# A change to a kernel

A Trainium2 kernel in Tile for eight cores. Each change is traced through the code before it is run; then its result is given, and at the end why.

## The inputs

From the reference program:

~~~python
kernel_name = 'mk_metaformer_d1_conv_nchw256_r4_a75ec5'
_drawn_inputs = setup_float32
def setup_float32(seed: int=0):
    np.random.seed(seed)
    _w = jnp.asarray
    def _rec_inputs():
        import jax
        import jax.numpy as jnp
        _gk = jax.random.key(0)
        x = 7.22e-05 + 1 * jax.random.normal(jax.random.fold_in(_gk, 1), (8, 64, 16, 16), jnp.float32)
        return x
    x = _rec_inputs()
    def _L0_conv_setup():
        import jax, jax.numpy as jnp
        import numpy as np
        key = jax.random.key(0)
        ks = jax.random.split(key, 7)
        B, C, H, W = (8, 64, 16, 16)
        Ck, Cv, Co = (32, 32, 64)
        s = lambda fan_in: 1.0 / np.sqrt(fan_in)
        return {'x': jax.random.normal(ks[0], (B, C, H, W), dtype=jnp.float32), 'w_kq': jax.random.normal(ks[1], (Ck, C), dtype=jnp.float32) * s(C), 'b_kq': jax.random.normal(ks[2], (Ck,), dtype=jnp.float32) * s(C), 'w_v': jax.random.normal(ks[3], (Cv, C), dtype=jnp.float32) * s(C), 'b_v': jax.random.normal(ks[4], (Cv,), dtype=jnp.float32) * s(C), 'w_o': jax.random.normal(ks[5], (Co, Cv), dtype=jnp.float32) * s(Cv), 'b_o': jax.random.normal(ks[6], (Co,), dtype=jnp.float32) * s(Cv)}
    _L0_conv_all = _L0_conv_setup()
    _L0_conv_in = {k: v for k, v in _L0_conv_all.items() if k in ('w_kq', 'b_kq', 'w_v', 'b_v', 'w_o', 'b_o')}
    del _L0_conv_all
    def _L0_ffn_setup():
        import jax, jax.numpy as jnp
        import numpy as np
        N_EXPERTS = 8
        TOP_K = 2
        key = jax.random.key(0)
        ks = jax.random.split(key, 5)
        B, T, C, E, H = (8, 512, 64, 8, 682)
        scale = 1.0 / np.sqrt(C)
        return {'x': jax.random.normal(ks[0], (B, T, C), dtype=jnp.float32), 'router_w': jax.random.normal(ks[1], (E, C), dtype=jnp.float32) * scale, 'w1': jax.random.normal(ks[2], (E, H, C), dtype=jnp.float32) * scale, 'w2': jax.random.normal(ks[3], (E, C, H), dtype=jnp.float32) * (1.0 / np.sqrt(H)), 'w3': jax.random.normal(ks[4], (E, H, C), dtype=jnp.float32) * scale}
    _L0_ffn_all = _L0_ffn_setup()
    _L0_ffn_in = {k: v for k, v in _L0_ffn_all.items() if k in ('router_w', 'w1', 'w2', 'w3')}
    del _L0_ffn_all
    return {'x': x, 'L0_conv_w_kq': _L0_conv_in['w_kq'], 'L0_conv_b_kq': _L0_conv_in['b_kq'], 'L0_conv_w_v': _L0_conv_in['w_v'], 'L0_conv_b_v': _L0_conv_in['b_v'], 'L0_conv_w_o': _L0_conv_in['w_o'], 'L0_conv_b_o': _L0_conv_in['b_o'], 'L0_ffn_router_w': _L0_ffn_in['router_w'], 'L0_ffn_w1': _L0_ffn_in['w1'], 'L0_ffn_w2': _L0_ffn_in['w2'], 'L0_ffn_w3': _L0_ffn_in['w3']}
def setup_float32(seed=0):
    import zlib
    import numpy as np
    out = dict(_drawn_inputs(seed))
    spreads = {}
    factors = {'L0_conv_b_kq': 4.796}
    for name, (base, spread) in spreads.items():
        noise = np.random.default_rng([zlib.crc32(name.encode()), seed]).standard_normal(out[name].shape)
        drawn = base * np.exp(spread * noise) if base else spread * noise
        out[name] = jnp.asarray(drawn.astype(out[name].dtype))
    for name, factor in factors.items():
        out[name] = (out[name] * factor).astype(out[name].dtype)
    return out
def setup_inputs():
    return {k: jnp.asarray(v).astype(jnp.bfloat16) for k, v in setup_float32(0).items()}
~~~

## The kernel

This version passes the check below.

~~~python
import concourse.tile as tile
from concourse import mybir
from concourse.masks import make_identity
F32 = mybir.dt.float32
BF = mybir.dt.bfloat16
ACT = mybir.ActivationFunctionType
OP = mybir.AluOpType
AX = mybir.AxisListType
NP = 4
NJ = 11
def input_shard_spec():
    return {"x": (("core_a", "core_b", "hbm"), None, None, None)}
def kernel(tc, ins, outs):
    nc = tc.nc
    ins = {k: v[tuple(slice(None) for _ in v.shape)] for k, v in ins.items()}
    x = ins["x"].rearrange("b c h w -> (b c) (h w)")
    out = outs[0][:, :, :, :]
    with tc.sbuf_pool(name="sb", bufs=1) as sb:
        _body(tc, nc, sb, ins, x, out)
def _body(tc, nc, sb, ins, x, out):
    w1, w3, w2 = ins["L0_ffn_w1"], ins["L0_ffn_w3"], ins["L0_ffn_w2"]
    xs = sb.tile([64, 256], BF, name="xs")
    nc.sync.dma_start(out=xs[:], in_=x)
    wkq = sb.tile([32, 64], BF, name="wkq")
    nc.scalar.dma_start(out=wkq[:], in_=ins["L0_conv_w_kq"])
    wv = sb.tile([32, 64], BF, name="wv")
    wo = sb.tile([64, 32], BF, name="wo")
    bkq = sb.tile([32, 1], BF, name="bkq")
    bv = sb.tile([32, 1], BF, name="bv")
    bo = sb.tile([1, 64], BF, name="bo")
    rw = sb.tile([8, 64], BF, name="rw")
    nc.scalar.dma_start(out=wo[:], in_=ins["L0_conv_w_o"])
    nc.scalar.dma_start(out=wv[:], in_=ins["L0_conv_w_v"])
    nc.gpsimd.dma_start(out=bkq[:], in_=ins["L0_conv_b_kq"].unsqueeze(1))
    nc.gpsimd.dma_start(out=bv[:], in_=ins["L0_conv_b_v"].unsqueeze(1))
    nc.gpsimd.dma_start(out=bo[:], in_=ins["L0_conv_b_o"].unsqueeze(0))
    nc.gpsimd.dma_start(out=rw[:], in_=ins["L0_ffn_router_w"])
    wn = sb.tile([128, 2, NP, NJ, 64], BF, name="wn")
    n2 = sb.tile([128, 4, 704], BF, name="n2")
    nc.vector.memset(wn[:, :, :, 10, :], 0.0)
    nc.vector.memset(n2[:, :, 682:704], 0.0)
    for pg in range(2):
        for s, w in enumerate((w1, w3)):
            for h in range(2):
                src = w.rearrange("(P h) r c -> h P r c", h=2)[h][2 * pg : 2 * pg + 2]
                nc.sync.dma_start(
                    out=wn[64 * h : 64 * h + 64, s, 2 * pg : 2 * pg + 2, 0:10, :],
                    in_=src[:, 0:640, :].rearrange("P (p j) c -> p P j c", p=64),
                )
        src = w2[4 * pg : 4 * pg + 4].rearrange("e c r -> c e r")
        nc.sync.dma_start(out=n2[64 * pg : 64 * pg + 64, :, 0:682], in_=src)
    for s, w in enumerate((w1, w3)):
        for h in range(2):
            src = w.rearrange("(P h) r c -> h P r c", h=2)[h]
            nc.scalar.dma_start(
                out=wn[64 * h : 64 * h + 42, s, :, 10, :],
                in_=src[:, 640:682, :].rearrange("P p c -> p P c"),
            )
    nc.scalar.preload_act_table_set("natural_log_exp_and_others")
    ident = sb.tile([128, 128], BF, name="ident")
    make_identity(nc, ident[:])
    cen = sb.tile([64, 64], BF, name="cen")
    nc.gpsimd.tensor_scalar(cen[:], ident[0:64, 0:64], -1.0 / 64, None, op0=OP.add)
    ones = sb.tile([128, 128], BF, name="ones")
    nc.gpsimd.memset(ones[:], 1.0)
    mean64 = sb.tile([64, 32], BF, name="mean64")
    nc.gpsimd.memset(mean64[:], 1.0 / 64)
    eps6 = sb.tile([128, 1], F32, name="eps6")
    nc.gpsimd.memset(eps6[:], 1e-6)
    eps5 = sb.tile([128, 1], F32, name="eps5")
    nc.gpsimd.memset(eps5[:], 1e-5)
    sel = sb.tile([8, 8, 128], BF, name="sel")
    nc.gpsimd.memset(sel[:], 1.0)
    nc.gpsimd.affine_select(
        out=sel[:], in_=sel[:], pattern=[[1, 8], [0, 128]], compare_op=OP.is_equal, fill=0.0, base=0, channel_multiplier=-1
    )
    wT = sb.tile([128, 2, NP, 6, 128], BF, name="wT")
    w2T = sb.tile([128, NP, NJ, 64], BF, name="w2T")
    hs = sb.tile([128, NP * NJ, 256], BF, name="hs")
    hm = sb.tile([128, NP * NJ, 256], BF, name="hm")
    with tc.psum_pool(name="ps1", bufs=1) as ps1:
        def pa(shape, dtype=F32):
            return ps1.tile(shape, dtype, name="pa", tag="a", bufs=5)
        p_xc = pa([64, 256])
        nc.tensor.matmul(p_xc[:], lhsT=cen[:], rhs=xs[:])
        sq = sb.tile([64, 256], BF, name="sq")
        nc.scalar.activation(sq[:], p_xc[:], ACT.Square)
        xc = sb.tile([64, 256], BF, name="xc")
        nc.vector.tensor_copy(xc[:], p_xc[:])
        p_w = pa([64, 256], BF)
        nc.tensor.transpose(p_w[:, 0:32], wkq[:], ident[0:32, 0:32])
        nc.tensor.transpose(p_w[0:32, 32:96], wo[:], ident[0:64, 0:64])
        nc.tensor.transpose(p_w[:, 96:104], rw[:], ident[0:8, 0:8])
        wkqT = sb.tile([64, 32], BF, name="wkqT")
        nc.vector.tensor_copy(wkqT[:], p_w[:, 0:32])
        woT = sb.tile([32, 64], BF, name="woT")
        nc.vector.tensor_copy(woT[:], p_w[0:32, 32:96])
        rwT = sb.tile([64, 8], BF, name="rwT")
        nc.vector.tensor_copy(rwT[:], p_w[:, 96:104])
        p_var = pa([32, 256])
        nc.tensor.matmul(p_var[:], lhsT=mean64[:], rhs=sq[:])
        p_kq = pa([32, 256])
        nc.tensor.matmul(p_kq[:], lhsT=wkqT[:], rhs=xc[:])
        lr = sb.tile([32, 256], F32, name="lr")
        nc.scalar.activation(lr[:], p_var[:], ACT.Ln, bias=eps6[0:32, :])
        r = sb.tile([32, 256], F32, name="r")
        nc.scalar.activation(r[:], lr[:], ACT.Exp, scale=-0.5)
        t0 = sb.tile([32, 256], BF, name="t0")
        nc.vector.tensor_tensor(t0[:], p_kq[:], r[:], op=OP.mult)
        tb = sb.tile([32, 256], BF, name="tb")
        bkq32 = sb.tile([32, 1], F32, name="bkq32")
        nc.vector.tensor_copy(bkq32[:], bkq[:])
        nc.vector.tensor_scalar(tb[:], t0[:], bkq32[:], None, op0=OP.add)
        p_small = pa([128, 512])
        for i in range(2):
            nc.tensor.matmul(p_small[:, i : i + 1], lhsT=sq[:, 128 * i : 128 * i + 128], rhs=mean64[:, 0:1])
        lrT = sb.tile([128, 2], F32, name="lrT")
        nc.scalar.activation(lrT[:], p_small[:, 0:2], ACT.Ln, bias=eps6[:])
        rT = sb.tile([128, 2], F32, name="rT")
        nc.scalar.activation(rT[:], lrT[:], ACT.Exp, scale=-0.5)
        p_v = pa([128, 512])
        nc.tensor.matmul(p_v[0:64, 0:64], lhsT=wv[:], rhs=woT[:])
        wvoT = sb.tile([64, 64], BF, name="wvoT")
        nc.vector.tensor_copy(wvoT[:], p_v[0:64, 0:64])
        bvb = sb.tile([32, 128], BF, name="bvb")
        nc.vector.tensor_copy(bvb[:], bv[:].to_broadcast([32, 128]))
        nc.tensor.matmul(p_v[:, 64:128], lhsT=bvb[:], rhs=woT[:], start=True, stop=False)
        nc.tensor.matmul(p_v[:, 64:128], lhsT=ones[0:1, :], rhs=bo[:], start=False, stop=True)
        p_xT = pa([128, 2, 64], BF)
        for i in range(2):
            nc.tensor.transpose(p_xT[:, i, :], xs[:, 128 * i : 128 * i + 128], ident[0:64, 0:64])
        bb = sb.tile([128, 64], F32, name="bb")
        nc.scalar.copy(bb[:], p_v[:, 64:128])
        xTb = sb.tile([128, 2, 64], F32, name="xTb")
        for i in range(2):
            nc.vector.tensor_tensor(xTb[:, i, :], p_xT[:, i, :], bb[:], op=OP.add)
        p_vv = pa([128, 2, 64])
        vT = sb.tile([128, 2, 64], BF, name="vT")
        for i in range(2):
            nc.tensor.matmul(p_vv[:, i, :], lhsT=xc[:, 128 * i : 128 * i + 128], rhs=wvoT[:])
            nc.scalar.activation(vT[:, i, :], p_vv[:, i, :], ACT.Copy, scale=rT[:, i : i + 1])
        nmx = sb.tile([128, 2], F32, name="nmx")
        zz = sb.tile([128, 2], F32, name="zz")
        rz = sb.tile([128, 2], F32, name="rz")
        et = sb.tile([128, 2, 256], BF, name="et")
        eT = sb.tile([128, 2, 256], BF, name="eT")
        t32 = sb.tile([128, 2, 64], F32, name="t32")
        st = sb.tile([128, 2, 6], F32, name="st")
        mv = sb.tile([128, 2, 2], F32, name="mv")
        p_s = pa([128, 2, 256])
        for i in range(2):
            nc.tensor.matmul(p_s[:, i, :], lhsT=tb[:, 128 * i : 128 * i + 128], rhs=t0[:])
        for i in range(2):
            nc.vector.tensor_reduce(nmx[:, i : i + 1], p_s[:, i, :], axis=AX.X, op=OP.max, negate=True)
            nc.scalar.activation(et[:, i, :], p_s[:, i, :], ACT.Exp, bias=nmx[:, i : i + 1], accum_out=zz[:, i : i + 1])
        for i in range(2):
            nc.vector.reciprocal(rz[:, i : i + 1], zz[:, i : i + 1])
            p_eT = pa([128, 2, 128], BF)
            for j in range(2):
                nc.tensor.transpose(p_eT[:, j, :], et[:, i, 128 * j : 128 * j + 128], ident[:])
            nc.vector.tensor_copy(eT[:, i, :], p_eT[:].rearrange("p a b -> p (a b)"))
            p_o = pa([128, 64])
            for j in range(2):
                nc.tensor.matmul(
                    p_o[:], lhsT=eT[:, i, 128 * j : 128 * j + 128], rhs=vT[:, j, :], start=(j == 0), stop=(j == 1)
                )
            nc.vector.scalar_tensor_tensor(t32[:, i, :], p_o[:], rz[:, i : i + 1], xTb[:, i, :], op0=OP.mult, op1=OP.add)
            nc.vector.bn_stats(st[:, i, :], t32[:, i, :])
            nc.vector.bn_aggr(mv[:, i, :], st[:, i, :])
        lr2 = sb.tile([128, 2], F32, name="lr2")
        nc.scalar.activation(lr2[:], mv[:, :, 1], ACT.Ln, bias=eps5[:])
        rs = sb.tile([128, 2], F32, name="rs")
        nc.scalar.activation(rs[:], lr2[:], ACT.Exp, scale=-0.5)
        nc.scalar.preload_act_table_set("silu_and_others")
        tn = sb.tile([128, 2, 64], F32, name="tn")
        tnd = sb.tile([128, 2, 2, 64], BF, name="tnd")
        for i in range(2):
            nc.vector.tensor_scalar(
                tn[:, i, :], t32[:, i, :], mv[:, i, 0:1], rs[:, i : i + 1], op0=OP.subtract, op1=OP.mult
            )
        nc.vector.tensor_copy(tnd[:], tn[:].unsqueeze(2).to_broadcast([128, 2, 2, 64]))
        lo = sb.tile([128, 2, 64], BF, name="lo")
        nc.gpsimd.tensor_tensor(lo[:], tn[:], tnd[:, :, 0, :], op=OP.subtract)
        p_t = pa([128, 512], BF)
        for i in range(2):
            nc.tensor.transpose(p_t[:, 128 * i : 128 * i + 128], tnd[:, i, :, :], ident[:])
        tnT = sb.tile([128, 256], BF, name="tnT")
        nc.vector.tensor_copy(tnT[:], p_t[:, 0:256])
        for i in range(2):
            nc.tensor.transpose(p_t[0:64, 256 + 128 * i : 384 + 128 * i], lo[:, i, :], ident[:])
        loT = sb.tile([64, 256], BF, name="loT")
        nc.vector.tensor_copy(loT[:], p_t[0:64, 256:512])
        thi = sb.tile([128, 2, 64], BF, name="thi")
        tlo = sb.tile([128, 2, 64], BF, name="tlo")
        nc.gpsimd.tensor_copy(thi[:], t32[:])
        nc.gpsimd.tensor_tensor(tlo[:], t32[:], thi[:], op=OP.subtract)
        p_l = pa([128, 2, 8])
        for i in range(2):
            nc.tensor.matmul(p_l[:, i, :], lhsT=tnT[0:64, 128 * i : 128 * i + 128], rhs=rwT[:], start=True, stop=False)
            nc.tensor.matmul(p_l[:, i, :], lhsT=loT[:, 128 * i : 128 * i + 128], rhs=rwT[:], start=False, stop=True)
        top = sb.tile([128, 2, 8], F32, name="top")
        for i in range(2):
            nc.vector.max(top[:, i, :], p_l[:, i, :])
        d = sb.tile([128, 2, 8], F32, name="d")
        nc.vector.tensor_tensor(d[:], p_l[:], top[:, :, 0:1].to_broadcast([128, 2, 8]), op=OP.subtract)
        msk = sb.tile([128, 2, 8], F32, name="msk")
        nc.vector.tensor_tensor(msk[:], p_l[:], top[:, :, 1:2].to_broadcast([128, 2, 8]), op=OP.is_ge)
        th = sb.tile([128, 2, 8], F32, name="th")
        nc.scalar.activation(th[:], d[:], ACT.Tanh, scale=0.5)
        den = sb.tile([128, 2, 8], F32, name="den")
        nc.vector.tensor_scalar(den[:], th[:], -1.0, 1.0, op0=OP.mult, op1=OP.add)
        nc.vector.reciprocal(den[:], den[:])
        ee = sb.tile([128, 2, 2, 8], F32, name="ee")
        nc.vector.scalar_tensor_tensor(ee[:, 0], th[:], 1.0, den[:], op0=OP.add, op1=OP.mult)
        nc.vector.tensor_tensor(ee[:, 1], ee[:, 0], msk[:], op=OP.mult)
        sums = sb.tile([128, 2, 2], F32, name="sums")
        nc.vector.tensor_reduce(sums[:], ee[:], axis=AX.X, op=OP.add)
        S = sb.tile([128, 2], F32, name="S")
        nc.vector.scalar_tensor_tensor(S[:], sums[:, 0], 1e-9, sums[:, 1], op0=OP.mult, op1=OP.add)
        nc.vector.reciprocal(S[:], S[:])
        g = sb.tile([128, 2, 8], BF, name="g")
        nc.vector.tensor_tensor(g[:], ee[:, 1], S[:].unsqueeze(2).to_broadcast([128, 2, 8]), op=OP.mult)
        p_g = pa([8, 256], BF)
        for i in range(2):
            nc.tensor.transpose(p_g[:, 128 * i : 128 * i + 128], g[:, i, :], ident[:])
        gT = sb.tile([8, 256], BF, name="gT")
        nc.vector.tensor_copy(gT[:], p_g[:])
        ev = [0]
        def evac(dst, src):
            eng = nc.scalar.copy if ev[0] % 2 == 0 else nc.vector.tensor_copy
            eng(dst, src)
            ev[0] += 1
        for P in range(NP):
            for s in range(2):
                pw = ps1.tile([128, 6, 128], BF, name="pw", tag="w", bufs=3)
                for m in range(5):
                    nc.tensor.transpose(
                        pw[:, m, :], wn[:, s, P, 2 * m : 2 * m + 2, :].rearrange("p a c -> p (a c)"), ident[:]
                    )
                hp = slice(64 * (P % 2), 64 * (P % 2) + 64)
                nc.tensor.transpose(pw[hp, 5, :], wn[:, s, P, 10, :], ident[:])
                evac(wT[:, s, P, 0:5, :], pw[:, 0:5, :])
                evac(wT[hp, s, P, 5, :], pw[hp, 5, :])
            pg, pp = P // 2, P % 2
            rows = slice(64 * pg, 64 * pg + 64)
            pw = ps1.tile([128, NJ, 64], BF, name="pw2", tag="w", bufs=3)
            for j in range(NJ):
                for e in range(2):
                    st_ = n2[rows, 2 * pp + e, j:640:10] if j < 10 else n2[rows, 2 * pp + e, 640:704]
                    nc.tensor.transpose(pw[64 * e : 64 * e + 64, j, :], st_, ident[rows, rows])
            evac(w2T[:, P, :, :], pw[:])
    gx = sb.tile([128, 8, 256], BF, name="gx")
    with tc.psum_pool(name="ps2", bufs=1, reuse_waits="tile") as ps2:
        for q in range(4):
            pG = ps2.tile([128, 2, 256], F32, name="pG", tag="m", bufs=3)
            for e in range(2):
                nc.tensor.matmul(pG[:, e, :], lhsT=sel[:, 2 * q + e, :], rhs=gT[:])
            nc.vector.tensor_tensor(
                gx[:, 2 * q : 2 * q + 2, :], pG[:], tnT[:].unsqueeze(1).to_broadcast([128, 2, 256]), op=OP.mult
            )
        units = [[], []]
        for P in range(NP):
            for h in range(2):
                units[h] += [(P, j) for j in range(h, 10, 2)]
            units[P % 2].append((P, 10))
        p_y = ps2.tile([128, 128], F32, name="p_y", tag="y")
        for i in range(2):
            o = p_y[64 * i : 64 * i + 64, :]
            nc.tensor.matmul(o, lhsT=thi[:, i, :], rhs=ident[:], start=True, stop=False)
            nc.tensor.matmul(o, lhsT=tlo[:, i, :], rhs=ident[:], start=False, stop=False)
        n = NP * NJ
        for k in range(n // 4):
            p1 = ps2.tile([128, 4, 256], F32, name="p1", tag="h1", bufs=2)
            grp = [(h, units[h][2 * k + a]) for h in range(2) for a in range(2)]
            for a in (0, 2, 1, 3):
                h, (P, j) = grp[a]
                rows = slice(64 * h, 64 * h + 64)
                nc.tensor.matmul(p1[:, a, :], lhsT=wT[rows, 0, P, j // 2, :], rhs=tnT[rows, :])
            nc.scalar.activation(hs[:, 4 * k : 4 * k + 4, :], p1[:], ACT.Silu)
            for v in range(2):
                p3 = ps2.tile([128, 2, 256], F32, name="p3", tag="m", bufs=3)
                for a in range(2):
                    h, (P, j) = grp[2 * v + a]
                    rows = slice(64 * h, 64 * h + 64)
                    for e in range(2):
                        nc.tensor.matmul(
                            p3[64 * e : 64 * e + 64, a, :],
                            lhsT=wT[rows, 1, P, j // 2, 64 * e : 64 * e + 64],
                            rhs=gx[rows, 2 * P + e, :],
                        )
                v0 = 4 * k + 2 * v
                nc.vector.tensor_tensor(hm[:, v0 : v0 + 2, :], p3[:], hs[:, v0 : v0 + 2, :], op=OP.mult)
                for a in range(2):
                    h, (P, j) = grp[2 * v + a]
                    for i in range(2):
                        nc.tensor.matmul(
                            p_y[64 * i : 64 * i + 64, :],
                            lhsT=w2T[:, P, j, :],
                            rhs=hm[:, v0 + a, 128 * i : 128 * i + 128],
                            start=False,
                            stop=(v0 + a == n - 1),
                        )
        yo = sb.tile([128, 128], BF, name="yo")
        nc.vector.tensor_copy(yo[:], p_y[:])
    every = sb.tile([128, 8, 128], BF, name="every")
    with tc.collective(replica_groups=[list(range(8))], shared_outs=[every[:]], sems=1) as cc:
        (recv,) = cc.sems
        inc = cc.remote_dma_broadcast_einops(every[:], yo[:], remote_sem=recv, repeat="R p f -> S p R f")
        cc.wait_inc(recv, inc, acquire=[every[:]])
    o4 = out.rearrange("r c h w -> c r (h w)")
    for i, eng in enumerate((nc.sync, nc.scalar)):
        eng.dma_start(out=o4[:, :, 128 * i : 128 * i + 128], in_=every[64 * i : 64 * i + 64, :, :])
~~~

## The check

Each version is built for the chip and then run in the instruction-level simulator with its race detector on. The run must end, and the outputs must be finite and agree with the reference within bounds. A version can fail by a data race, a semaphore race, a deadlock, NaN or inf, wrong values, a read of memory that it has not written, or a refusal by the build. The simulator fills memory that was never written with NaN and refuses most reads of bytes that still belong to an earlier tile. Tile gives a tile its slot at its first write; tiles of one tag take their slots in the order in which the code first writes them, while other ready work may be reordered; a deadlock over slots is found when the kernel is built. The race detector takes semaphore waits and drains, with what follows from them, as order. Queue order serves between TensorE's matmuls and transposes, except in the row-tile case below; on another engine it does not order a compute instruction's write after an earlier compute instruction's read, whatever the distance. It also counts as data races, when nothing orders them, two engines on one PSUM bank and 32-partition quadrant, reads included; two matmuls from different row tiles of one tiling mode into one bank and quadrant; and two Pool instructions in which different Q7 cores both read or both write the same 16 partitions, the cores being counted from each operand's start partition. A wait on an engine's compute instruction covers its earlier compute instructions. Most reads of SBUF or PSUM bytes last written under another tensor's name are refused, padding included.

## Change 1, to the kernel above

~~~diff
--- before.py
+++ after.py
@@ -1,171 +1,221 @@
-import concourse.tile as tile
 from concourse import mybir
-from concourse.masks import make_identity
 F32 = mybir.dt.float32
 BF = mybir.dt.bfloat16
 ACT = mybir.ActivationFunctionType
 OP = mybir.AluOpType
 AX = mybir.AxisListType
-NP = 4
-NJ = 11
+ENG = mybir.EngineType
+NE = 8
+NM = 5
+MAIN = 640
+REM = 42
+CORES = ("core_a", "core_b", "hbm")
 def input_shard_spec():
-    return {"x": (("core_a", "core_b", "hbm"), None, None, None)}
+    return {
+        "x": (CORES, None, None, None),
+        "L0_ffn_w1": (CORES, None, None),
+        "L0_ffn_w2": (CORES, None, None),
+        "L0_ffn_w3": (CORES, None, None),
+    }
 def kernel(tc, ins, outs):
     nc = tc.nc
     ins = {k: v[tuple(slice(None) for _ in v.shape)] for k, v in ins.items()}
-    x = ins["x"].rearrange("b c h w -> (b c) (h w)")
     out = outs[0][:, :, :, :]
     with tc.sbuf_pool(name="sb", bufs=1) as sb:
-        _body(tc, nc, sb, ins, x, out)
-def _body(tc, nc, sb, ins, x, out):
-    w1, w3, w2 = ins["L0_ffn_w1"], ins["L0_ffn_w3"], ins["L0_ffn_w2"]
+        wall = [
+            sb.tile([128, NE, 384], BF, name="w13a"),
+            sb.tile([128, NE, 320], BF, name="w13b"),
+            sb.tile([128, NE, 384], BF, name="w2all"),
+        ]
+        every = sb.tile([128, NE, 128], BF, name="every")
+        with tc.collective(
+            replica_groups=[list(range(8))], shared_outs=[w[:] for w in wall] + [every[:]], sems=4
+        ) as cc:
+            with tc.manual_schedule(engines={ENG.PE, ENG.Activation, ENG.DVE, ENG.SP}):
+                _body(tc, nc, sb, ins, out, cc, wall, every)
+def _body(tc, nc, sb, ins, out, cc, wall, every):
+    x = ins["x"].rearrange("b c h w -> (b c) (h w)")
+    w1, w3, w2 = (ins["L0_ffn_" + k].rearrange("e r c -> (e r) c") for k in ("w1", "w3", "w2"))
+    def bcast(k, dst, src):
+        inc = cc.remote_dma_broadcast_einops(dst[:], src, remote_sem=cc.sems[k], repeat="R p f -> S p R f")
+        cc.wait_inc(cc.sems[k], inc, acquire=[dst[:]])
+    ident = sb.tile([128, 128], BF, name="ident")
+    nc.vector.memset(ident[:], 1.0)
+    nc.gpsimd.affine_select(
+        out=ident[:], in_=ident[:], pattern=[[-1, 128]], compare_op=OP.is_equal, fill=0.0, base=0, channel_multiplier=1
+    )
     xs = sb.tile([64, 256], BF, name="xs")
-    nc.sync.dma_start(out=xs[:], in_=x)
     wkq = sb.tile([32, 64], BF, name="wkq")
-    nc.scalar.dma_start(out=wkq[:], in_=ins["L0_conv_w_kq"])
     wv = sb.tile([32, 64], BF, name="wv")
     wo = sb.tile([64, 32], BF, name="wo")
     bkq = sb.tile([32, 1], BF, name="bkq")
     bv = sb.tile([32, 1], BF, name="bv")
     bo = sb.tile([1, 64], BF, name="bo")
     rw = sb.tile([8, 64], BF, name="rw")
-    nc.scalar.dma_start(out=wo[:], in_=ins["L0_conv_w_o"])
-    nc.scalar.dma_start(out=wv[:], in_=ins["L0_conv_w_v"])
+    w13n = [sb.tile([128, NM * 64], BF, name=f"wn{s}") for s in range(2)]
+    w13r = [sb.tile([64, 64], BF, name=f"wr{s}") for s in range(2)]
+    n2 = sb.tile([64, 704], BF, name="n2")
+    for s in range(2):
+        nc.vector.memset(w13r[s][:], 0.0)
+    nc.vector.memset(n2[:, 682:704], 0.0)
+    nc.sync.dma_start(out=xs[:], in_=x)
+    nc.scalar.dma_start(out=wkq[:], in_=ins["L0_conv_w_kq"])
     nc.gpsimd.dma_start(out=bkq[:], in_=ins["L0_conv_b_kq"].unsqueeze(1))
+    for s, w in enumerate((w1, w3)):
+        nc.sync.dma_start(out=w13n[s][:], in_=w[0:MAIN].rearrange("(p m) c -> p (m c)", p=128))
+    for s, w in enumerate((w1, w3)):
+        nc.sync.dma_start(out=w13r[s][0:REM, :], in_=w[MAIN:682])
+    nc.sync.dma_start(out=n2[:, 0:682], in_=w2)
+    nc.gpsimd.dma_start(out=wo[:], in_=ins["L0_conv_w_o"])
+    nc.gpsimd.dma_start(out=wv[:], in_=ins["L0_conv_w_v"])
     nc.gpsimd.dma_start(out=bv[:], in_=ins["L0_conv_b_v"].unsqueeze(1))
     nc.gpsimd.dma_start(out=bo[:], in_=ins["L0_conv_b_o"].unsqueeze(0))
     nc.gpsimd.dma_start(out=rw[:], in_=ins["L0_ffn_router_w"])
-    wn = sb.tile([128, 2, NP, NJ, 64], BF, name="wn")
-    n2 = sb.tile([128, 4, 704], BF, name="n2")
-    nc.vector.memset(wn[:, :, :, 10, :], 0.0)
-    nc.vector.memset(n2[:, :, 682:704], 0.0)
-    for pg in range(2):
-        for s, w in enumerate((w1, w3)):
-            for h in range(2):
-                src = w.rearrange("(P h) r c -> h P r c", h=2)[h][2 * pg : 2 * pg + 2]
-                nc.sync.dma_start(
-                    out=wn[64 * h : 64 * h + 64, s, 2 * pg : 2 * pg + 2, 0:10, :],
-                    in_=src[:, 0:640, :].rearrange("P (p j) c -> p P j c", p=64),
-                )
-        src = w2[4 * pg : 4 * pg + 4].rearrange("e c r -> c e r")
-        nc.sync.dma_start(out=n2[64 * pg : 64 * pg + 64, :, 0:682], in_=src)
-    for s, w in enumerate((w1, w3)):
-        for h in range(2):
-            src = w.rearrange("(P h) r c -> h P r c", h=2)[h]
-            nc.scalar.dma_start(
-                out=wn[64 * h : 64 * h + 42, s, :, 10, :],
-                in_=src[:, 640:682, :].rearrange("P p c -> p P c"),
-            )
     nc.scalar.preload_act_table_set("natural_log_exp_and_others")
-    ident = sb.tile([128, 128], BF, name="ident")
-    make_identity(nc, ident[:])
+    mean64 = sb.tile([64, 32], BF, name="mean64")
+    nc.vector.memset(mean64[:], 1.0 / 64)
+    eps6 = sb.tile([128, 1], F32, name="eps6")
+    nc.vector.memset(eps6[:], 1e-6)
+    eps5 = sb.tile([128, 1], F32, name="eps5")
+    nc.vector.memset(eps5[:], 1e-5)
+    ones = sb.tile([1, 128], BF, name="ones")
+    nc.vector.memset(ones[:], 1.0)
+    sel = sb.tile([8, 8, 64], BF, name="sel")
+    nc.vector.memset(sel[:], 1.0)
+    nc.gpsimd.affine_select(
+        out=sel[:], in_=sel[:], pattern=[[1, 8], [0, 64]], compare_op=OP.is_equal, fill=0.0, base=0, channel_multiplier=-1
+    )
     cen = sb.tile([64, 64], BF, name="cen")
-    nc.gpsimd.tensor_scalar(cen[:], ident[0:64, 0:64], -1.0 / 64, None, op0=OP.add)
-    ones = sb.tile([128, 128], BF, name="ones")
-    nc.gpsimd.memset(ones[:], 1.0)
-    mean64 = sb.tile([64, 32], BF, name="mean64")
-    nc.gpsimd.memset(mean64[:], 1.0 / 64)
-    eps6 = sb.tile([128, 1], F32, name="eps6")
-    nc.gpsimd.memset(eps6[:], 1e-6)
-    eps5 = sb.tile([128, 1], F32, name="eps5")
-    nc.gpsimd.memset(eps5[:], 1e-5)
-    sel = sb.tile([8, 8, 128], BF, name="sel")
-    nc.gpsimd.memset(sel[:], 1.0)
-    nc.gpsimd.affine_select(
-        out=sel[:], in_=sel[:], pattern=[[1, 8], [0, 128]], compare_op=OP.is_equal, fill=0.0, base=0, channel_multiplier=-1
-    )
-    wT = sb.tile([128, 2, NP, 6, 128], BF, name="wT")
-    w2T = sb.tile([128, NP, NJ, 64], BF, name="w2T")
-    hs = sb.tile([128, NP * NJ, 256], BF, name="hs")
-    hm = sb.tile([128, NP * NJ, 256], BF, name="hm")
+    nc.vector.tensor_scalar(cen[:], ident[0:64, 0:64], -1.0 / 64, None, op0=OP.add)
+    wloc = [sb.tile([128, 384], BF, name="l0"), sb.tile([128, 320], BF, name="l1"), sb.tile([128, 384], BF, name="l2")]
     with tc.psum_pool(name="ps1", bufs=1) as ps1:
         def pa(shape, dtype=F32):
-            return ps1.tile(shape, dtype, name="pa", tag="a", bufs=5)
+            return ps1.tile(shape, dtype, name="pa", tag="a", bufs=8)
         p_xc = pa([64, 256])
         nc.tensor.matmul(p_xc[:], lhsT=cen[:], rhs=xs[:])
+        p_xc2 = pa([64, 256])
+        nc.tensor.matmul(p_xc2[:], lhsT=cen[:], rhs=xs[:])
         sq = sb.tile([64, 256], BF, name="sq")
         nc.scalar.activation(sq[:], p_xc[:], ACT.Square)
         xc = sb.tile([64, 256], BF, name="xc")
-        nc.vector.tensor_copy(xc[:], p_xc[:])
-        p_w = pa([64, 256], BF)
+        nc.vector.tensor_copy(xc[:], p_xc2[:])
+        p_w = pa([64, 32], BF)
         nc.tensor.transpose(p_w[:, 0:32], wkq[:], ident[0:32, 0:32])
-        nc.tensor.transpose(p_w[0:32, 32:96], wo[:], ident[0:64, 0:64])
-        nc.tensor.transpose(p_w[:, 96:104], rw[:], ident[0:8, 0:8])
         wkqT = sb.tile([64, 32], BF, name="wkqT")
         nc.vector.tensor_copy(wkqT[:], p_w[:, 0:32])
-        woT = sb.tile([32, 64], BF, name="woT")
-        nc.vector.tensor_copy(woT[:], p_w[0:32, 32:96])
-        rwT = sb.tile([64, 8], BF, name="rwT")
-        nc.vector.tensor_copy(rwT[:], p_w[:, 96:104])
         p_var = pa([32, 256])
         nc.tensor.matmul(p_var[:], lhsT=mean64[:], rhs=sq[:])
         p_kq = pa([32, 256])
         nc.tensor.matmul(p_kq[:], lhsT=wkqT[:], rhs=xc[:])
+        p_vT = pa([128, 2])
+        for i in range(2):
+            nc.tensor.matmul(p_vT[:, i : i + 1], lhsT=sq[:, 128 * i : 128 * i + 128], rhs=mean64[:, 0:1])
         lr = sb.tile([32, 256], F32, name="lr")
         nc.scalar.activation(lr[:], p_var[:], ACT.Ln, bias=eps6[0:32, :])
         r = sb.tile([32, 256], F32, name="r")
         nc.scalar.activation(r[:], lr[:], ACT.Exp, scale=-0.5)
+        lrT = sb.tile([128, 2], F32, name="lrT")
+        nc.scalar.activation(lrT[:], p_vT[:], ACT.Ln, bias=eps6[:])
+        rT = sb.tile([128, 2], F32, name="rT")
+        nc.scalar.activation(rT[:], lrT[:], ACT.Exp, scale=-0.5)
+        bkq32 = sb.tile([32, 1], F32, name="bkq32")
+        nc.vector.tensor_copy(bkq32[:], bkq[:])
+        p_w13 = pa([128, 704], BF)
+        for s in range(2):
+            o = slice(64 * s, 64 * s + 64)
+            for m in range(NM):
+                nc.tensor.transpose(p_w13[o, 128 * m : 128 * m + 128], w13n[s][:, 64 * m : 64 * m + 64], ident[:])
+        nc.scalar.copy(wloc[0][:], p_w13[:, 0:384])
+        bcast(0, wall[0], wloc[0][:])
         t0 = sb.tile([32, 256], BF, name="t0")
         nc.vector.tensor_tensor(t0[:], p_kq[:], r[:], op=OP.mult)
         tb = sb.tile([32, 256], BF, name="tb")
-        bkq32 = sb.tile([32, 1], F32, name="bkq32")
-        nc.vector.tensor_copy(bkq32[:], bkq[:])
         nc.vector.tensor_scalar(tb[:], t0[:], bkq32[:], None, op0=OP.add)
-        p_small = pa([128, 512])
-        for i in range(2):
-            nc.tensor.matmul(p_small[:, i : i + 1], lhsT=sq[:, 128 * i : 128 * i + 128], rhs=mean64[:, 0:1])
-        lrT = sb.tile([128, 2], F32, name="lrT")
-        nc.scalar.activation(lrT[:], p_small[:, 0:2], ACT.Ln, bias=eps6[:])
-        rT = sb.tile([128, 2], F32, name="rT")
-        nc.scalar.activation(rT[:], lrT[:], ACT.Exp, scale=-0.5)
-        p_v = pa([128, 512])
-        nc.tensor.matmul(p_v[0:64, 0:64], lhsT=wv[:], rhs=woT[:])
-        wvoT = sb.tile([64, 64], BF, name="wvoT")
-        nc.vector.tensor_copy(wvoT[:], p_v[0:64, 0:64])
+        p_s = [pa([128, 256]) for _ in range(2)]
+        for i in range(2):
+            nc.tensor.matmul(p_s[i][:], lhsT=tb[:, 128 * i : 128 * i + 128], rhs=t0[:])
+        for s in range(2):
+            o = slice(64 * s, 64 * s + 64)
+            nc.tensor.transpose(p_w13[o, 640:704], w13r[s][:], ident[0:64, 0:64])
+        nc.scalar.copy(wloc[1][:], p_w13[:, 384:704])
+        bcast(1, wall[1], wloc[1][:])
+        p_sm = pa([128, 256], BF)
+        nc.tensor.transpose(p_sm[0:32, 0:64], wo[:], ident[0:64, 0:64])
+        nc.tensor.transpose(p_sm[0:64, 64:72], rw[:], ident[0:8, 0:8])
+        nc.tensor.transpose(p_sm[64:128, 64:72], rw[:], ident[0:8, 0:8])
+        for i in range(2):
+            nc.tensor.transpose(p_sm[:, 128 + 64 * i : 192 + 64 * i], xs[:, 128 * i : 128 * i + 128], ident[0:64, 0:64])
+        woT = sb.tile([32, 64], BF, name="woT")
+        nc.vector.tensor_copy(woT[:], p_sm[0:32, 0:64])
+        rwT = sb.tile([128, 8], BF, name="rwT")
+        nc.vector.tensor_copy(rwT[:], p_sm[:, 64:72])
         bvb = sb.tile([32, 128], BF, name="bvb")
         nc.vector.tensor_copy(bvb[:], bv[:].to_broadcast([32, 128]))
-        nc.tensor.matmul(p_v[:, 64:128], lhsT=bvb[:], rhs=woT[:], start=True, stop=False)
-        nc.tensor.matmul(p_v[:, 64:128], lhsT=ones[0:1, :], rhs=bo[:], start=False, stop=True)
-        p_xT = pa([128, 2, 64], BF)
-        for i in range(2):
-            nc.tensor.transpose(p_xT[:, i, :], xs[:, 128 * i : 128 * i + 128], ident[0:64, 0:64])
-        bb = sb.tile([128, 64], F32, name="bb")
-        nc.scalar.copy(bb[:], p_v[:, 64:128])
-        xTb = sb.tile([128, 2, 64], F32, name="xTb")
-        for i in range(2):
-            nc.vector.tensor_tensor(xTb[:, i, :], p_xT[:, i, :], bb[:], op=OP.add)
-        p_vv = pa([128, 2, 64])
-        vT = sb.tile([128, 2, 64], BF, name="vT")
-        for i in range(2):
-            nc.tensor.matmul(p_vv[:, i, :], lhsT=xc[:, 128 * i : 128 * i + 128], rhs=wvoT[:])
-            nc.scalar.activation(vT[:, i, :], p_vv[:, i, :], ACT.Copy, scale=rT[:, i : i + 1])
         nmx = sb.tile([128, 2], F32, name="nmx")
         zz = sb.tile([128, 2], F32, name="zz")
         rz = sb.tile([128, 2], F32, name="rz")
         et = sb.tile([128, 2, 256], BF, name="et")
         eT = sb.tile([128, 2, 256], BF, name="eT")
+        for i in range(2):
+            nc.vector.tensor_reduce(nmx[:, i : i + 1], p_s[i][:], axis=AX.X, op=OP.max, negate=True)
+        for i in range(2):
+            nc.scalar.activation(
+                et[:, i, :], p_s[i][:], ACT.Exp, bias=nmx[:, i : i + 1], accum_out=zz[:, i : i + 1]
+            )
+        p_v = pa([128, 128])
+        nc.tensor.matmul(p_v[0:64, 0:64], lhsT=wv[:], rhs=woT[:])
+        wvoT = sb.tile([64, 64], BF, name="wvoT")
+        nc.vector.tensor_copy(wvoT[:], p_v[0:64, 0:64])
+        nc.tensor.matmul(p_v[:, 64:128], lhsT=bvb[:], rhs=woT[:], start=True, stop=False)
+        nc.tensor.matmul(p_v[:, 64:128], lhsT=ones[:], rhs=bo[:], start=False, stop=True)
+        p_vv = pa([128, 2, 64])
+        for i in range(2):
+            nc.tensor.matmul(p_vv[:, i, :], lhsT=xc[:, 128 * i : 128 * i + 128], rhs=wvoT[:])
+        vT = sb.tile([128, 2, 64], BF, name="vT")
+        for i in range(2):
+            nc.vector.tensor_scalar(vT[:, i, :], p_vv[:, i, :], rT[:, i : i + 1], None, op0=OP.mult)
+        bb = sb.tile([128, 64], F32, name="bb")
+        nc.vector.tensor_copy(bb[:], p_v[:, 64:128])
+        xTb = sb.tile([128, 2, 64], F32, name="xTb")
+        nc.vector.tensor_tensor(
+            xTb[:],
+            p_sm[:, 128:256].rearrange("p (a c) -> p a c", a=2),
+            bb[:].unsqueeze(1).to_broadcast([128, 2, 64]),
+            op=OP.add,
+        )
         t32 = sb.tile([128, 2, 64], F32, name="t32")
         st = sb.tile([128, 2, 6], F32, name="st")
         mv = sb.tile([128, 2, 2], F32, name="mv")
-        p_s = pa([128, 2, 256])
-        for i in range(2):
-            nc.tensor.matmul(p_s[:, i, :], lhsT=tb[:, 128 * i : 128 * i + 128], rhs=t0[:])
-        for i in range(2):
-            nc.vector.tensor_reduce(nmx[:, i : i + 1], p_s[:, i, :], axis=AX.X, op=OP.max, negate=True)
-            nc.scalar.activation(et[:, i, :], p_s[:, i, :], ACT.Exp, bias=nmx[:, i : i + 1], accum_out=zz[:, i : i + 1])
-        for i in range(2):
+        p_eT = []
+        for i in range(2):
+            p = pa([128, 2, 128], BF)
+            p_eT.append(p)
+            for j in range(2):
+                nc.tensor.transpose(p[:, j, :], et[:, i, 128 * j : 128 * j + 128], ident[:])
+            nc.vector.tensor_copy(eT[:, i, :], p[:].rearrange("p a b -> p (a b)"))
             nc.vector.reciprocal(rz[:, i : i + 1], zz[:, i : i + 1])
-            p_eT = pa([128, 2, 128], BF)
-            for j in range(2):
-                nc.tensor.transpose(p_eT[:, j, :], et[:, i, 128 * j : 128 * j + 128], ident[:])
-            nc.vector.tensor_copy(eT[:, i, :], p_eT[:].rearrange("p a b -> p (a b)"))
-            p_o = pa([128, 64])
+        p_w2 = pa([128, 384], BF)
+        for m in range(NM):
+            nc.tensor.transpose(p_w2[:, 64 * m : 64 * m + 64], n2[:, m:MAIN:NM], ident[0:64, 0:64])
+        for h in range(2):
+            nc.tensor.transpose(p_w2[64 * h : 64 * h + 64, 320:384], n2[:, MAIN:704], ident[0:64, 0:64])
+        nc.scalar.copy(wloc[2][:], p_w2[:])
+        bcast(2, wall[2], wloc[2][:])
+        p_o = []
+        for i in range(2):
+            p = pa([128, 64])
+            p_o.append(p)
             for j in range(2):
                 nc.tensor.matmul(
-                    p_o[:], lhsT=eT[:, i, 128 * j : 128 * j + 128], rhs=vT[:, j, :], start=(j == 0), stop=(j == 1)
+                    p[:], lhsT=eT[:, i, 128 * j : 128 * j + 128], rhs=vT[:, j, :], start=(j == 0), stop=(j == 1)
                 )
-            nc.vector.scalar_tensor_tensor(t32[:, i, :], p_o[:], rz[:, i : i + 1], xTb[:, i, :], op0=OP.mult, op1=OP.add)
+        for i in range(2):
+            nc.vector.scalar_tensor_tensor(
+                t32[:, i, :], p_o[i][:], rz[:, i : i + 1], xTb[:, i, :], op0=OP.mult, op1=OP.add
+            )
+        for i in range(2):
             nc.vector.bn_stats(st[:, i, :], t32[:, i, :])
+        for i in range(2):
             nc.vector.bn_aggr(mv[:, i, :], st[:, i, :])
         lr2 = sb.tile([128, 2], F32, name="lr2")
         nc.scalar.activation(lr2[:], mv[:, :, 1], ACT.Ln, bias=eps5[:])
@@ -173,40 +223,39 @@
         nc.scalar.activation(rs[:], lr2[:], ACT.Exp, scale=-0.5)
         nc.scalar.preload_act_table_set("silu_and_others")
         tn = sb.tile([128, 2, 64], F32, name="tn")
-        tnd = sb.tile([128, 2, 2, 64], BF, name="tnd")
+        tnd = sb.tile([128, 2, 3, 64], BF, name="tnd")
         for i in range(2):
             nc.vector.tensor_scalar(
                 tn[:, i, :], t32[:, i, :], mv[:, i, 0:1], rs[:, i : i + 1], op0=OP.subtract, op1=OP.mult
             )
-        nc.vector.tensor_copy(tnd[:], tn[:].unsqueeze(2).to_broadcast([128, 2, 2, 64]))
-        lo = sb.tile([128, 2, 64], BF, name="lo")
-        nc.gpsimd.tensor_tensor(lo[:], tn[:], tnd[:, :, 0, :], op=OP.subtract)
+        nc.vector.tensor_copy(tnd[:, :, 0:2, :], tn[:].unsqueeze(2).to_broadcast([128, 2, 2, 64]))
         p_t = pa([128, 512], BF)
         for i in range(2):
-            nc.tensor.transpose(p_t[:, 128 * i : 128 * i + 128], tnd[:, i, :, :], ident[:])
+            nc.tensor.transpose(p_t[:, 128 * i : 128 * i + 128], tnd[:, i, 0:2, :], ident[:])
+        nc.vector.tensor_tensor(tnd[:, :, 2, :], tn[:], tnd[:, :, 0, :], op=OP.subtract)
         tnT = sb.tile([128, 256], BF, name="tnT")
         nc.vector.tensor_copy(tnT[:], p_t[:, 0:256])
-        for i in range(2):
-            nc.tensor.transpose(p_t[0:64, 256 + 128 * i : 384 + 128 * i], lo[:, i, :], ident[:])
-        loT = sb.tile([64, 256], BF, name="loT")
-        nc.vector.tensor_copy(loT[:], p_t[0:64, 256:512])
+        p_t2 = pa([128, 256], BF)
+        for i in range(2):
+            nc.tensor.transpose(p_t2[:, 128 * i : 128 * i + 128], tnd[:, i, 1:3, :], ident[:])
+        hlT = sb.tile([128, 256], BF, name="hlT")
+        nc.vector.tensor_copy(hlT[:], p_t2[:])
         thi = sb.tile([128, 2, 64], BF, name="thi")
         tlo = sb.tile([128, 2, 64], BF, name="tlo")
         nc.gpsimd.tensor_copy(thi[:], t32[:])
         nc.gpsimd.tensor_tensor(tlo[:], t32[:], thi[:], op=OP.subtract)
         p_l = pa([128, 2, 8])
         for i in range(2):
-            nc.tensor.matmul(p_l[:, i, :], lhsT=tnT[0:64, 128 * i : 128 * i + 128], rhs=rwT[:], start=True, stop=False)
-            nc.tensor.matmul(p_l[:, i, :], lhsT=loT[:, 128 * i : 128 * i + 128], rhs=rwT[:], start=False, stop=True)
+            nc.tensor.matmul(p_l[:, i, :], lhsT=hlT[:, 128 * i : 128 * i + 128], rhs=rwT[:])
         top = sb.tile([128, 2, 8], F32, name="top")
         for i in range(2):
             nc.vector.max(top[:, i, :], p_l[:, i, :])
         d = sb.tile([128, 2, 8], F32, name="d")
         nc.vector.tensor_tensor(d[:], p_l[:], top[:, :, 0:1].to_broadcast([128, 2, 8]), op=OP.subtract)
+        th = sb.tile([128, 2, 8], F32, name="th")
+        nc.scalar.activation(th[:], d[:], ACT.Tanh, scale=0.5)
         msk = sb.tile([128, 2, 8], F32, name="msk")
         nc.vector.tensor_tensor(msk[:], p_l[:], top[:, :, 1:2].to_broadcast([128, 2, 8]), op=OP.is_ge)
-        th = sb.tile([128, 2, 8], F32, name="th")
-        nc.scalar.activation(th[:], d[:], ACT.Tanh, scale=0.5)
         den = sb.tile([128, 2, 8], F32, name="den")
         nc.vector.tensor_scalar(den[:], th[:], -1.0, 1.0, op0=OP.mult, op1=OP.add)
         nc.vector.reciprocal(den[:], den[:])
@@ -225,88 +274,67 @@
             nc.tensor.transpose(p_g[:, 128 * i : 128 * i + 128], g[:, i, :], ident[:])
         gT = sb.tile([8, 256], BF, name="gT")
         nc.vector.tensor_copy(gT[:], p_g[:])
-        ev = [0]
-        def evac(dst, src):
-            eng = nc.scalar.copy if ev[0] % 2 == 0 else nc.vector.tensor_copy
-            eng(dst, src)
-            ev[0] += 1
-        for P in range(NP):
-            for s in range(2):
-                pw = ps1.tile([128, 6, 128], BF, name="pw", tag="w", bufs=3)
-                for m in range(5):
-                    nc.tensor.transpose(
-                        pw[:, m, :], wn[:, s, P, 2 * m : 2 * m + 2, :].rearrange("p a c -> p (a c)"), ident[:]
-                    )
-                hp = slice(64 * (P % 2), 64 * (P % 2) + 64)
-                nc.tensor.transpose(pw[hp, 5, :], wn[:, s, P, 10, :], ident[:])
-                evac(wT[:, s, P, 0:5, :], pw[:, 0:5, :])
-                evac(wT[hp, s, P, 5, :], pw[hp, 5, :])
-            pg, pp = P // 2, P % 2
-            rows = slice(64 * pg, 64 * pg + 64)
-            pw = ps1.tile([128, NJ, 64], BF, name="pw2", tag="w", bufs=3)
-            for j in range(NJ):
-                for e in range(2):
-                    st_ = n2[rows, 2 * pp + e, j:640:10] if j < 10 else n2[rows, 2 * pp + e, 640:704]
-                    nc.tensor.transpose(pw[64 * e : 64 * e + 64, j, :], st_, ident[rows, rows])
-            evac(w2T[:, P, :, :], pw[:])
-    gx = sb.tile([128, 8, 256], BF, name="gx")
+    hs = sb.tile([128, 44, 256], BF, name="hs")
+    hm = sb.tile([128, 44, 256], BF, name="hm")
+    gx = sb.tile([128, NE, 256], BF, name="gx")
     with tc.psum_pool(name="ps2", bufs=1, reuse_waits="tile") as ps2:
         for q in range(4):
             pG = ps2.tile([128, 2, 256], F32, name="pG", tag="m", bufs=3)
             for e in range(2):
-                nc.tensor.matmul(pG[:, e, :], lhsT=sel[:, 2 * q + e, :], rhs=gT[:])
+                nc.tensor.matmul(pG[64:128, e, :], lhsT=sel[:, 2 * q + e, :], rhs=gT[:])
             nc.vector.tensor_tensor(
-                gx[:, 2 * q : 2 * q + 2, :], pG[:], tnT[:].unsqueeze(1).to_broadcast([128, 2, 256]), op=OP.mult
-            )
-        units = [[], []]
-        for P in range(NP):
-            for h in range(2):
-                units[h] += [(P, j) for j in range(h, 10, 2)]
-            units[P % 2].append((P, 10))
+                gx[64:128, 2 * q : 2 * q + 2, :],
+                pG[64:128],
+                tnT[64:128, :].unsqueeze(1).to_broadcast([64, 2, 256]),
+                op=OP.mult,
+            )
+        def wcol(e, m):
+            return wall[0][:, e, 128 * m : 128 * m + 128] if m < 3 else wall[1][:, e, 128 * (m - 3) : 128 * m - 256]
+        units = []
+        for m in range(NM):
+            for e in range(NE):
+                units.append([(e, wcol(e, m), slice(0, 128), wall[2][:, e, 64 * m : 64 * m + 64])])
+        for q in range(4):
+            units.append(
+                [
+                    (2 * q + h, wall[1][:, 2 * q + h, 256:320], slice(64 * h, 64 * h + 64),
+                     wall[2][64 * h : 64 * h + 64, 2 * q + h, 320:384])
+                    for h in range(2)
+                ]
+            )
         p_y = ps2.tile([128, 128], F32, name="p_y", tag="y")
         for i in range(2):
             o = p_y[64 * i : 64 * i + 64, :]
             nc.tensor.matmul(o, lhsT=thi[:, i, :], rhs=ident[:], start=True, stop=False)
             nc.tensor.matmul(o, lhsT=tlo[:, i, :], rhs=ident[:], start=False, stop=False)
-        n = NP * NJ
-        for k in range(n // 4):
-            p1 = ps2.tile([128, 4, 256], F32, name="p1", tag="h1", bufs=2)
-            grp = [(h, units[h][2 * k + a]) for h in range(2) for a in range(2)]
-            for a in (0, 2, 1, 3):
-                h, (P, j) = grp[a]
-                rows = slice(64 * h, 64 * h + 64)
-                nc.tensor.matmul(p1[:, a, :], lhsT=wT[rows, 0, P, j // 2, :], rhs=tnT[rows, :])
-            nc.scalar.activation(hs[:, 4 * k : 4 * k + 4, :], p1[:], ACT.Silu)
-            for v in range(2):
-                p3 = ps2.tile([128, 2, 256], F32, name="p3", tag="m", bufs=3)
-                for a in range(2):
-                    h, (P, j) = grp[2 * v + a]
-                    rows = slice(64 * h, 64 * h + 64)
-                    for e in range(2):
-                        nc.tensor.matmul(
-                            p3[64 * e : 64 * e + 64, a, :],
-                            lhsT=wT[rows, 1, P, j // 2, 64 * e : 64 * e + 64],
-                            rhs=gx[rows, 2 * P + e, :],
-                        )
-                v0 = 4 * k + 2 * v
-                nc.vector.tensor_tensor(hm[:, v0 : v0 + 2, :], p3[:], hs[:, v0 : v0 + 2, :], op=OP.mult)
-                for a in range(2):
-                    h, (P, j) = grp[2 * v + a]
-                    for i in range(2):
-                        nc.tensor.matmul(
-                            p_y[64 * i : 64 * i + 64, :],
-                            lhsT=w2T[:, P, j, :],
-                            rhs=hm[:, v0 + a, 128 * i : 128 * i + 128],
-                            start=False,
-                            stop=(v0 + a == n - 1),
-                        )
+        def ymm(u):
+            for e, w, cols, w2s in units[u]:
+                ks = slice(0, 128) if len(units[u]) == 1 else cols
+                for i in range(2):
+                    nc.tensor.matmul(
+                        p_y[64 * i : 64 * i + 64, :],
+                        lhsT=w2s,
+                        rhs=hm[ks, u, 128 * i : 128 * i + 128],
+                        start=False,
+                        stop=(u == 43),
+                    )
+        for k in range(22):
+            p1 = ps2.tile([128, 2, 256], F32, name="p1", tag="h1", bufs=3)
+            p3 = ps2.tile([128, 2, 256], F32, name="p3", tag="m", bufs=3)
+            for a in range(2):
+                for e, w, cols, w2s in units[2 * k + a]:
+                    nc.tensor.matmul(p1[cols, a, :], lhsT=w[0:64], rhs=tnT[0:64, :])
+                    nc.tensor.matmul(p3[cols, a, :], lhsT=w[64:128], rhs=gx[64:128, e, :])
+            nc.scalar.activation(hs[:, 2 * k : 2 * k + 2, :], p1[:], ACT.Silu)
+            nc.vector.tensor_tensor(hm[:, 2 * k : 2 * k + 2, :], p3[:], hs[:, 2 * k : 2 * k + 2, :], op=OP.mult)
+            if k >= 2:
+                for u in (2 * k - 4, 2 * k - 3):
+                    ymm(u)
+        for u in range(40, 44):
+            ymm(u)
         yo = sb.tile([128, 128], BF, name="yo")
         nc.vector.tensor_copy(yo[:], p_y[:])
-    every = sb.tile([128, 8, 128], BF, name="every")
-    with tc.collective(replica_groups=[list(range(8))], shared_outs=[every[:]], sems=1) as cc:
-        (recv,) = cc.sems
-        inc = cc.remote_dma_broadcast_einops(every[:], yo[:], remote_sem=recv, repeat="R p f -> S p R f")
-        cc.wait_inc(recv, inc, acquire=[every[:]])
+    bcast(3, every, yo[:])
     o4 = out.rearrange("r c h w -> c r (h w)")
     for i, eng in enumerate((nc.sync, nc.scalar)):
         eng.dma_start(out=o4[:, :, 128 * i : 128 * i + 128], in_=every[64 * i : 64 * i + 64, :, :])
~~~

### Trace

1. Hunks in order.
- Header: `make_identity` goes; `NE`, `NM`, `MAIN`, `REM` arrive. The shard spec now splits w1, w2 and w3 by expert.
- `kernel`: three `wall` tiles and `every`, one collective with `sems=4`, and `manual_schedule` over PE, Activation, DVE and SP.
- Loads: `w13n` [128,320], `w13r` [64,64], `n2` [64,704]; constants move to DVE memsets and Pool selects.
- ps1: tag "a" goes from 5 to 8 slots, tag "w" is gone; new tiles `p_xc2`, `p_vT`, `p_w13`, two `p_s`, `p_sm`, `p_w2`; three broadcasts.
- Routing: `tnd` has three parts, and `hlT` feeds one K=128 matmul.
- ps2: `pG` writes only partitions 64:128; `units` has 44 entries; `p1`/`p3` are one bank each with 3 slots; `ymm` feeds `p_y` two trips late.
- Tail: `bcast(3, ...)`.

2. Shapes and values of the weights. A core's w1 is 682 rows. `w[0:MAIN].rearrange("(p m) c -> p (m c)", p=128)` places row 5p+m at partition p, block m. The transpose of block m gives column p = row 5p+m, and `n2[:, m:MAIN:NM]` picks 128 columns m, m+5, ..., which match. The remainder is rows 640:682, 42 of 64; `w13r` is zeroed before its DMA and `n2[:, 682:704]` is zeroed, so padding is finite and contributes zero. `wloc` widths are 384, 320 and 384, equal to the `wall` widths. `wcol` for m=4 takes 128:256 of `w13b`, and 256:320 holds the remainder. The values agree.

3. PSUM space and slots. Eight "a" slots are eight banks; `p_w13` takes 704·2 = 1408 B, one bank. First writes: `p_xc`, `p_xc2`, `p_w`, `p_var`, `p_kq`, `p_vT`, `p_w13`, `p_s[0]`, then ninth `p_s[1]`, which needs the slot that Square on `p_xc` releases, already earlier on ACT. Tenth, `p_sm`, needs the `xc` copy; `p_v` the `wkqT` copy; `p_vv` the Ln of `p_var`; `p_eT` tiles the `t0` multiply and the Ln of `p_vT`. `p_w2` is fifteenth and needs `wloc[1]`'s copy, which depends only on transposes ahead on PE. Does a fixed order close a cycle here? Each release comes from an instruction whose inputs precede the waiting PE write, so none. ps2 uses 3+1+3 = 7 banks.

4. Two engines on one bank. `nc.scalar.copy(wloc[0][:], p_w13[:, 0:384])` reads the bank into which PE later transposes columns 640:704. They are accesses to one tensor, where Tile serializes same-bank pairs of different engines. `p_v` and `p_sm` close by the same ordering. `p_xc`, read by ACT, and `p_xc2`, read by DVE, lie in separate banks.

5. Broadcasts. Each `bcast(k, ...)` uses its own `cc.sems[k]`, so increments of different transfers cannot meet one wait. On every core, send k is issued ahead of wait k, so the cores do not wait in a ring. Which engine carries the wait is not printed. `acquire=[dst[:]]` stands before the reads of `wall` in ps2.

6. Routing. `tnd[:, i, 1:3, :]` holds hi and lo, and `rwT` has the router twice, from the transposes to `p_sm[0:64, 64:72]` and `p_sm[64:128, 64:72]`. One K=128 matmul gives hi·w + lo·w. `gx[64:128]` is written whole and read only there.

7. Accumulate bits. `p_y` opens with `start=True` on 0:64 and on 64:128, which are disjoint quadrants, and then only adds. In `p1` and `p3` no group accumulates, so a second start clearing the first column block's bits costs nothing.

8. Row tiles in `p1` and `p3`. `lhsT=w[0:64]` always writes `p1`; `lhsT=w[64:128]` always writes `p3`. These are different banks, so the two row tiles never share one within a trip. `pG` uses K=8 at row 0 and shares tag "m"; between its matmuls and a `p3` in the same slot stands the DVE read of `pG`, on which the slot's release rests.

9. Row tiles in `p_y`. For u = 0 and a middle u = 20 the unit has one entry, `w2s` is 128 rows, and `hm[0:128]` gives K=128: a single row tile. For u = 40 the unit has two entries, with `wall[2][64 * h : 64 * h + 64, 2 * q + h, 320:384]` and `ks = cols`. The order of issue is:
- h=0, i=0: rows 0–63, output `p_y[0:64]`
- h=0, i=1: rows 0–63, output `p_y[64:128]`
- h=1, i=0: rows 64–127, output `p_y[0:64]`
- h=1, i=1: rows 64–127, output `p_y[64:128]`

All have K=64 and M=64, hence one 64×64 tiling mode. The first and third come from different row tiles into the same bank and quadrants 0 and 1; the second and fourth do so in quadrants 2 and 3.

10. Does anything order the first and third? Both read `hm[..., 40, ...]`, written by a single DVE multiply at k=20, and `wall[2]`, acquired long before; the third therefore needs no newer wait. Only the PE queue stands between them. The Trainium skill's PSUM page says that different row tiles cannot access one bank at the same time and that software must synchronize them; two such writes raise the collision error. Tile gives a TensorE pair queue order only and leaves row tiles to the author. The manual schedule fixes order but adds no wait. The pattern repeats for u = 41, 42 and 43, and across units (h=1 of u=40 against h=0 of u=41). The passing code kept K=128 for every `p_y` matmul after the seed, and gave each row tile its own bank in `p1` and `p3`; that separation is lost here.

11. Remaining places. `p_w2` transposes all read `n2` rows 0–63, one row tile. `p_w13` mixes K=128 and K=64 blocks, but they are different modes, and the remainder's two transposes share rows 0–63. `p_sm` inputs all start at row 0. `thi` and `tlo` on Pool cover the same partitions with the same cores.

12. Weighing. Values, slots and semaphores close on the printed lines. The unordered pair in `ymm(40)` is issued back to back on every schedule, since PE follows program order. The forecast is a data race: PSUM writes from row tiles 0 and 64 into `p_y`'s bank in the last four units.

Verdict before the run: it fails with a data race (chance of passing: 6 in 100).

### Result

The version failed with a data race.

~~~text
concourse.bass_interp.WorkerRaceCondition: Worker process crashed during simulation: 1 (exit code 1), 2 (exit code 1), 3 (exit code 1), 4 (exit code 1), 5 (exit code 1), 6 (exit code 1), 7 (exit code 1), 8 (exit code 1)
Worker 1 raised bass_rust.PsumBankConflict: PSUM bank conflict (core 0): PE WRITE(p_y_365) and the earlier PE WRITE(p_y_365) both use PSUM bank 3, partitions 0-31, and nothing orders them: the earlier instruction is PE instruction #486 and engine PE is only synchronized with PE instructions through #452. PSUM collision: two Tensor Engine matmuls from different row tiles (stationary operands at SBUF partitions 0 and 64, tiling mode 64x64) write the same PSUM bank quadrant (partitions 0-63 and 0-63) without ordering. The PE array runs different row tiles of one tiling mode concurrently; on trn2  [cut]
Prior Instruction I-634 :  PE Matmult wait:S[DVE_88]>=79 out=[dt.float32@p_y_365_set:[[128, 64], [1, 128]]] in=[dt.bfloat16@hm_344_set+10240:[[11264, 64], [1, 128]], dt.bfloat16@w2all_99_set+320:[[3072, 64], [1, 64]]] start_tensor_calc=False stop_tensor_calc=False tile_size=(64, 64) tile_position=(0, 0) ldweights=False  layer=timed_kernel
Current Instruction I-636 :  PE Matmult out=[dt.float32@p_y_365_set:[[128, 64], [1, 128]]] in=[dt.bfloat16@hm_344_set+731136:[[11264, 64], [1, 128]], dt.bfloat16@w2all_99_set+197312:[[3072, 64], [1, 64]]] start_tensor_calc=False stop_tensor_calc=False tile_size=(64, 64) tile_position=(64, 0) ldweights=False  layer=timed_kernel
Prior Instruction Traceback:
File "kernel.py", line 35, in kernel
_body(tc, nc, sb, ins, out, cc, wall, every)
File "kernel.py", line 334, in _body
ymm(u)
File "kernel.py", line 314, in ymm
nc.tensor.matmul(
~~~

## Trying a fix

Steps 9 and 10 found it: I-634 is `ymm(40)` with h=0, i=0 at tile_position (0, 0), I-636 is h=1, i=0 at (64, 0), both 64x64 into bank 3 through `p_y`. A repair must make each remainder product a single K=128 matmul.

~~~diff
--- before.py
+++ after.py
@@ -291,4 +291,5 @@
         def wcol(e, m):
             return wall[0][:, e, 128 * m : 128 * m + 128] if m < 3 else wall[1][:, e, 128 * (m - 3) : 128 * m - 256]
+        w2r = sb.tile([128, 4, 64], BF, name="w2r")
         units = []
         for m in range(NM):
@@ -299,5 +300,5 @@
                 [
                     (2 * q + h, wall[1][:, 2 * q + h, 256:320], slice(64 * h, 64 * h + 64),
-                     wall[2][64 * h : 64 * h + 64, 2 * q + h, 320:384])
+                     w2r[:, q, :])
                     for h in range(2)
                 ]
@@ -309,14 +310,13 @@
             nc.tensor.matmul(o, lhsT=tlo[:, i, :], rhs=ident[:], start=False, stop=False)
         def ymm(u):
-            for e, w, cols, w2s in units[u]:
-                ks = slice(0, 128) if len(units[u]) == 1 else cols
-                for i in range(2):
-                    nc.tensor.matmul(
-                        p_y[64 * i : 64 * i + 64, :],
-                        lhsT=w2s,
-                        rhs=hm[ks, u, 128 * i : 128 * i + 128],
-                        start=False,
-                        stop=(u == 43),
-                    )
+            w2s = units[u][0][3]
+            for i in range(2):
+                nc.tensor.matmul(
+                    p_y[64 * i : 64 * i + 64, :],
+                    lhsT=w2s,
+                    rhs=hm[:, u, 128 * i : 128 * i + 128],
+                    start=False,
+                    stop=(u == 43),
+                )
         for k in range(22):
             p1 = ps2.tile([128, 2, 256], F32, name="p1", tag="h1", bufs=3)
@@ -331,4 +331,6 @@
                 for u in (2 * k - 4, 2 * k - 3):
                     ymm(u)
+        for h in range(2):
+            nc.vector.tensor_copy(w2r[64 * h : 64 * h + 64, :, :], wall[2][64 * h : 64 * h + 64, h:8:2, 320:384])
         for u in range(40, 44):
             ymm(u)
~~~

`w2r` stacks expert 2q's remainder on rows 0 to 63 and expert 2q+1's on rows 64 to 127, the layout `hm` already has, so every product into `p_y` has K=128. The two DVE copies depend only on `wall[2]`, whose sends need nothing from ps2, so no cycle arises. The tile costs 512 bytes per partition. Untested parts are the tail broadcast, the output DMAs and the values, which leave a moderate risk. Chance of passing: 85 in 100.

The patched version passed the check.

The run confirms that products with K=128 remove the conflict and that nothing further on fails in the patched version; the patched version was not run on a chip. The patch cures the fault and keeps the change, giving up 512 bytes per partition and two DVE copies. The sentence before the patch, "must make each remainder product a single K=128 matmul", is too strong: against the race itself, a wait between the row tiles, or a PSUM bank for each, would also serve.

## Why change 1 failed

The deciding rule, in the message and on the Trainium skill's PSUM page, is that queue order does not serve between different row tiles of one tiling mode writing one bank and quadrant. Before the change, K=128 in every `p_y` matmul meant a single row tile.

A chip would be harmed: that page reports error 1004 for such writes at four or more fp32 columns, and these have 128. This kernel on a chip: not run.

The trace in hindsight. The forecast was right. Steps 9 and 10 decided it.

Step 5 is false in "Which engine carries the wait is not printed": by default `wait_inc` executes nothing and holds no engine; later accesses to the acquired buffers wait.

Step 12 is false in "issued back to back": step 9's own list puts the h=0, i=1 matmul between the pair.

The failing run stopped at this pair and so does not test the later pairs of step 10. The slots of step 3 were settled when the kernel was built; the patched version keeps the broadcasts of step 5, and its pass closes that doubt in the simulator only.

To carry over. When a change makes matmuls of less than full height, check whether two of one tiling mode have stationary operands in different row tiles while their outputs share a PSUM bank and quadrant, whether they accumulate or not. TensorE queue order does not order such a pair; it needs a wait or an explicit drain, separate banks or quadrants, different tiling modes, or a single row tile.
